# A change to a kernel

A Trainium2 kernel in raw Bass. Each change is traced through the code before it is run; then its result is given, and at the end why.

## The inputs

From the reference program:

~~~python
kernel_name = 'mk_vit_tower_cls_d1_tok_img512_r4_3752cc'
~~~

The reference program's inputs, by name, type and shape:

~~~text
x: float32 [64, 2, 104, 104]
cls_tok: float32 [1, 1, 128]
L0_tok_gamma: float32 [10, 104, 104]
L0_tok_beta: float32 [10, 104, 104]
L0_tok_W: float32 [128, 10, 8, 8]
L0_tok_b: float32 [128]
L0_attn_Wq: float32 [64, 128]
L0_attn_Wk: float32 [64, 128]
L0_attn_Wv: float32 [128, 128]
L0_attn_Wgk1: float32 [16, 128]
L0_attn_Wgk2: float32 [64, 16]
L0_attn_bgk2: float32 [64]
L0_attn_gnorm_w: float32 [32]
L0_attn_Wg: float32 [128, 128]
L0_attn_Wo: float32 [128, 128]
L0_ffn_router_w: float32 [128, 8]
L0_ffn_w1: float32 [8, 128, 512]
L0_ffn_b1: float32 [8, 512]
L0_ffn_w2: float32 [8, 512, 128]
L0_ffn_b2: float32 [8, 128]
L0_ffn_gamma: float32 [8, 128]
L0_ffn_beta: float32 [8, 128]
~~~

## The kernel

This version passes the check below. Parts that the changes do not touch are left out, as marked.

~~~python
from contextlib import ExitStack
import numpy as np
import concourse.bass as bass
from concourse import mybir
DT = mybir.dt
ALU = mybir.AluOpType
ACT = mybir.ActivationFunctionType
AX_X = mybir.AxisListType.X
F32, F16, BF16, I32, U32 = DT.float32, DT.float16, DT.bfloat16, DT.int32, DT.uint32
BATCH, CH, SIDE, PATCH, HALF = 64, 2, 104, 8, 4
GRID = SIDE // PATCH
HGRID = GRID + 1
ROWLEN = PATCH * SIDE
NSHIFT = 5
E_DIM = 128
TOK = GRID * GRID + 1
CHUNK = TOK // 2
NTOK = BATCH * TOK
GROUP = 8
NGROUP = BATCH // GROUP
MROWS, HROWS = GROUP * GRID, GROUP * HGRID
GTOK = GROUP * TOK
PAIRS = BATCH // 2
GPAIRS = GROUP // 2
PT = 2 * TOK
PTILES = -(-PT // 128)
PREST = PT - 128 * (PTILES - 1)
PCOLS = 128 * PTILES
NH, HK, HV = 4, 16, 32
NK = NH * HK
# ... lines 31 to 47 stand in the diff
N_CONCAT = float(CH * NSHIFT * SIDE * SIDE)
EPS_TOK, EPS_LN, EPS_GN, EPS_FFN = 1e-7, 1e-5, 1e-5, 1e-6
def const_layout():
    cols, at = {}, 0
# ... lines 52 to 58 stand in the diff
        at += n
    return cols, at
def const_array():
    cols, width = const_layout()
    c = np.zeros((128, width), np.float32)
    def put(name):
        a, b = cols[name]
        return c[:, a:b]
    put("ident")[:] = np.eye(128)
    wt = np.array([1 if m in (0, HGRID - 1) else 2 for m in range(HGRID)] * GROUP, np.float32)
    img_h = np.repeat(np.arange(GROUP), HGRID)
    img_m = np.concatenate([np.repeat(np.arange(GROUP), GRID), np.full(HROWS - MROWS, -1)])
    for k, img in enumerate((img_h, img_m)):
        same = (img_h[:, None] == img[None, :]).astype(np.float32)
        put("stat_all")[:HROWS, k * HROWS:(k + 1) * HROWS] = same * (1 + 2 * wt[:, None])
        put("stat_edge")[:HROWS, k * HROWS:(k + 1) * HROWS] = -same * wt[:, None]
    s = np.arange(CHUNK)
    put("causal")[:CHUNK] = s[:, None] <= s[None, :]
    r = np.arange(128)
    put("before")[:] = r[:, None] < r[None, :]
    put("eo")[:] = (r[:, None] // HK) % 2 == np.arange(2)[None, :]
    h = np.arange(128) // HV
    put("meanv")[:] = (h[:, None] == h[None, :]) / HV
    put("reset")[:] = (np.arange(TOK) % CHUNK != 0)[None, :]
    put("cls_sel")[0, :PT] = np.arange(PT) % TOK != 0
    put("cls_sel")[1, :PT] = np.arange(PT) % TOK == 0
    put("expert")[:] = np.arange(8)
    put("region")[:] = np.arange(8) * REGION
# ... lines 87 to 94 stand in the diff
def need(eng, sem, value):
    if not isinstance(value, int) or value > 0:
        eng.wait_ge(sem, value)
ARENA_WORDS = 30800
# ... lines 99 to 102 left out
class Chain:
# ... lines 104 to 107 left out
    def link(self, ins):
        self.n += 1
        ins.then_inc(self.sem, 1)
        self.eng.wait_ge(self.sem, self.base + self.n)
# ... lines 112 to 116 left out
        apart(self.eng)
MAIN_FILLS = [(0, 4), (4, 7), (7, 10), (10, 13)]
HALF_FILLS = [(0, 4), (4, 8), (8, 11), (11, 14)]
GROUP_DMAS = 2 * GROUP + 2
# ... lines 121 to 128 stand in the diff
        def sem(name):
            return ctx.enter_context(nc.semaphore(name))
        cst = sb("cst", [128, cwidth])
        def con(name, p=128):
            x, y = cols[name]
            return cst[0:p, x:y]
        ident = con("ident")
        eps = con("eps")
        h = sb("h", [128, PAIRS, PTILES, E_DIM])
        wt = sb("wt", [128, NSHIFT, E_DIM])
        bt = sb("bt", [128, PTILES, E_DIM])
        mv1, bns1 = sb("mv1", [128, PAIRS * PTILES, 2]), sb("bns1", [128, 2, PTILES, 6])
        rstd1, nb1 = sb("rstd1", [128, PAIRS * PTILES]), sb("nb1", [128, PAIRS * PTILES])
        wproj = sb("wproj", [128, 6, E_DIM])
        nbgk = sb("nbgk", [128, 1])
        gnorm = sb("gnorm", [128, 1])
        rw = sb("rw", [128, NEXP])
        arena = sb("arena", [128, ARENA_WORDS])
        class Arena:
            def __init__(self):
                self.at = 0
            def take(self, *shape, dt=F32):
                n = int(np.prod(shape))
                words = n if dt in (F32, I32, U32) else (n + 1) // 2
                v = arena[:, self.at:self.at + words]
                self.at += words
                assert self.at <= ARENA_WORDS, self.at
                if dt is not F32:
                    v = v.bitcast(dt)
                if len(shape) > 1:
                    names = " ".join(f"d{i}" for i in range(len(shape)))
                    v = v.rearrange(f"p ({names}) -> p {names}", **{f"d{i}": s for i, s in enumerate(shape)})
                return v
# ... lines 162 to 183 left out
        A1 = Arena()
# ... lines 185 to 190 left out
        decay = two(TOK)
        qd, kd = two(2, TOK), two(TOK)
        gate, l_g = two(PT), two(PT)
        val = two(4, E_DIM)
        att = A1.take(NH, 4, CHUNK)
        k_tok = A1.take(128)
        state = A1.take(128)
        o_sq, fac = (A1.take(PT) for _ in range(2))
        o_f = A1.take(PCOLS)
        rs1 = A1.take(PAIRS * PTILES)
        bns2, mv2 = A1.take(PTILES, 6), A1.take(PTILES, 2)
        rs2, rstd2, nb2 = A1.take(PTILES), A1.take(PTILES), A1.take(PTILES)
        row = [A1.take(2, PTILES, XW) for _ in range(ROWS)]
        xn2_t = A1.take(PCOLS)
        lg, mx = A1.take(PTILES, NEXP), A1.take(PTILES, 8)
        mi = A1.take(PTILES, 8, dt=U32)
        ef, oh = A1.take(PTILES, 2), A1.take(PTILES, 2, NEXP)
        om = A1.take(PTILES + 1, NEXP, dt=BF16)
        earlier_tok, same_tile = A1.take(128, dt=BF16), A1.take(128, dt=BF16)
        base, pos, pp = A1.take(NEXP), A1.take(PTILES, NEXP), A1.take(PTILES, 2, NEXP)
        slot_f, dif, edif, den = A1.take(PTILES, 2), A1.take(PTILES), A1.take(PTILES), A1.take(PTILES)
        slot_i = [A1.take(PTILES, 2, dt=I32) for _ in range(ROWS)]
        ids = A1.take(PTILES)
        cnt = A1.take(NEXP)
        cnt_all, pad_f = A1.take(NEXP), A1.take(NEXP)
# ... lines 216 to 222 stand in the diff
        b2_all, gam_all, bet_all = (A2.take(NEXP, E_DIM) for _ in range(3))
        w1_hi, w1_lo = A2.take(NEXP, FF, dt=F16), A2.take(NEXP, FF, dt=F16)
        w2_sb = A2.take(NEXP, FC, E_DIM)
        w1_raw = A2.take(NEXP, FF)
        at = A2.at
        A3 = Arena()
        A3.at = at - NEXP * FF
        x_sl = [A3.take(2, XW) for _ in range(XBUF)]
        x_hi, x_lo = [A3.take(SLOT, dt=F16) for _ in range(2)], [A3.take(SLOT, dt=F16) for _ in range(2)]
        hid = [A3.take(FC, SLOT)]
        assert A3.at <= at
        A3.at = at
        hid.append(A3.take(FC, SLOT))
        A3.at = 0
        x_b2 = [A3.take(2, E_DIM) for _ in range(2)]
        res = [A3.take(2, E_DIM) for _ in range(2)]
        nrm, scl = A3.take(2, E_DIM), A3.take(2, E_DIM)
# ... lines 240 to 255 stand in the diff
            "slots_ready rank_used lg_ready max_ready best_ready pos_ready gate_done row_copied sc0 sc1 sc2 sc3 "
# ... lines 257 to 264 stand in the diff
        x_loaded = [S["xl0"], S["xl1"]]
        SPARE[:] = [sem("passed")]
        block = ctx.enter_context(nc.Block())
        x_sl_loaded = [S[f"xs{n}"] for n in range(XBUF)]
# ... lines 269 to 275 stand in the diff
        def pairs(eng, chain, base, step):
            for p in range(PAIRS + LAST_LAG):
                def at(lag, work, *args):
                    q = p - lag
                    if 0 <= q < PAIRS:
# ... lines 281 to 285 left out
        STEADY_TILES = range(12, 12 + XBUF * ((NTILE - 12) // XBUF))
        def tiles(eng, chain, base, steps, step):
            experts, loads = [], []
            def iteration(i, u, n):
                if n == 0:
                    regs = [eng.alloc_register(name=f"expert_{len(loads)}_{r}") for r in range(2 * XBUF)]
                    loads.append(regs)
                    experts[:] = [bass.RuntimeValue.of_register_unchecked(r, min_val=0, max_val=NEXP - 1) for r in regs]
                    eng.load(regs, expert_tab[0:1, bass.ds(u, 1), :].rearrange("p o e -> p (o e)"))
                def at(lag, work, *args):
                    q = i - lag
                    if not isinstance(q, int) or 0 <= q < NTILE:
                        work(q, (n - lag) % XBUF, u + (n - lag) // XBUF, experts[XBUF + n - lag], *args)
# ... lines 299 to 303 left out
            u0 = STEADY_TILES.start // XBUF
            with eng.Fori(u0, STEADY_TILES.stop // XBUF) as u:
                for n in range(XBUF):
                    chain.start(base + (XBUF * u + (n - XBUF * u0)) * steps)
                    iteration(XBUF * u + n, u, n)
                    assert chain.n == steps, chain.n
            base += steps * len(STEADY_TILES)
            for i in range(STEADY_TILES.stop, NTILE + LAST_TILE_LAG):
                chain.start(base)
                iteration(i, i // XBUF, i % XBUF)
                base += chain.n
            return base
        def expert_sync(sp):
            sp.wait_ge(S["y_full"], PAIRS)
            sp.dma_start(w1_raw, a["L0_ffn_w1"].rearrange("e d f -> d e f")).then_inc(S["w1_loaded"], 16)
            for e in range(NEXP):
                sp.dma_start(w2_sb[:, e], a["L0_ffn_w2"][e].rearrange("(c f) n -> f c n", c=FC)).then_inc(S["fw_loaded"], 16)
            for dst, name in ((b2_all, "L0_ffn_b2"), (gam_all, "L0_ffn_gamma"), (bet_all, "L0_ffn_beta")):
                src = a[name].rearrange("(o e) n -> o e n", o=1).to_broadcast([128, NEXP, E_DIM])
                sp.dma_start(dst, src).then_inc(S["fw_loaded"], 16)
            sp.wait_ge(S["pad_ready"], 2)
            sp.dma_start(xs_dram[NEXP * REGION:NEXP * REGION + SLOT, :].rearrange("(s p) w -> p s w", s=2), pad_row)\
              .then_inc(S["pad_stored"], 16)
            sp.wait_ge(S["pad_stored"], 16)
# ... lines 328 to 336 stand in the diff
            sp.load(regs, pad_i[0:1, :])
            for r in regs:
                first = bass.RuntimeValue.of_register_unchecked(r, min_val=0, max_val=NEXP * REGION - SLOT)
                sp.dma_start(xs_dram[bass.ds(first, SLOT), :].rearrange("(s p) w -> p s w", s=2), pad_row)\
                  .then_inc(S["pad_gone"], 16)
            sp.wait_ge(S["tab_ready"], 1)
            sp.wait_ge(S["w1_split"], NEXP)
            for sc in scattered:
                sp.wait_ge(sc, 32 * PTILES * PAIRS // ROWS)
            sp.wait_ge(S["pad_gone"], 16 * NEXP)
            def load(i, n):
                need(sp, S["y_ready"], i - XBUF + 1)
                r = sp.value_load(tile_tab[0:1, bass.ds(i, 1)], min_val=0, max_val=NEXP * REGION)
                sp.dma_start(x_sl[n], xs_dram[bass.ds(r, SLOT), :].rearrange("(s p) w -> p s w", s=2))\
# ... lines 351 to 369 stand in the diff
            sp.wait_ge(S["z_prep"], 1)
            n = 0
            def load(dst, src):
                nonlocal n
                n += 1
                sp.dma_start(dst, src).then_inc(S["w_loaded"], 16)
# ... lines 376 to 391 left out
            def load_group(g, par):
                need(sp, S["xmn_done"], g - 1)
                need(sp, S["xhn_done"], g - 1)
# ... lines 395 to 418 left out
        def _(pool):
# ... lines 420 to 433 left out
            def after(name, pair, each=1, part=1):
                if pair < PAIRS:
                    pool.wait_ge(S[name], each * pair + part)
            def scatter(p, n):
# ... lines 438 to 440 left out
                for t in range(PTILES):
                    rows = 128 if t < PTILES - 1 else PREST
                    for k in range(2):
# ... lines 444 to 452 left out
                            after("pos_ready", p + 1)
                        pool.indirect_dma_start(
                            xs_dram, bass.IndirectOffsetOnAxis(ap=slot_i[n][0:rows, t, k:k + 1], axis=0),
# ... lines 456 to 462 stand in the diff
            pool.wait_ge(S["pad_gone"], 16 * NEXP)
            def with_bias(i, n, u, e):
                pool.wait_ge(x_sl_loaded[n], 16 * u + 16)
                need(pool, S["t_ready"], i - 1)
                apart(pool)
# ... lines 468 to 485 stand in the diff
            pe.wait_ge(S["w_loaded"], 16 * N_WLOADS)
            pe.wait_ge(S["small_loaded"], 16 * N_SMALL)
            T, D = S["t_prep"], S["d_prep"]
            for s in range(NSHIFT):
                ins = pe.transpose(ps[s // 4][:, 128 * (s % 4):128 * (s % 4) + 128], wn[:, s, :], ident)
            ins.then_inc(T, 1)
            for k in range(2):
                pe.wait_ge(D, 2 + k + 1)
                for j in range(GRID):
                    ins = pe.transpose(ps[2 + 2 * k + j // 7][:, 65 * (j % 7):65 * (j % 7) + 65],
                                       gbp[k][0:65, j].rearrange("r a b -> r (a b)"), ident[0:65, 0:65])
                ins.then_inc(T, 1)
            for n, (w, rows) in enumerate(((0, NK), (1, NK), (3, 128), (4, 128))):
                ins = pe.transpose(ps[6][:, 128 * n:128 * n + rows], wn2[0:rows, w, :], ident[0:rows, 0:rows])
            ins.then_inc(T, 1)
            pe.transpose(ps[7][:, 0:128], wn2[:, 5, :], ident)
            pe.transpose(ps[7][:, 384:384 + NEXP * FC], b1_n[0:NEXP * FC, :], ident[0:NEXP * FC, 0:NEXP * FC])
            pe.transpose(ps[7][0:16, 128:128 + NK], wn2[0:NK, 2, 0:16], ident[0:NK, 0:NK]).then_inc(T, 1)
# ... lines 504 to 515 left out
            def transpose_fill(g, par, k):
                if k == 0:
                    pe.wait_ge(S["xmn_done"], g + 1)
                if k == 4:
                    pe.wait_ge(S["xhn_done"], g + 1)
# ... lines 521 to 525 left out
                ins.then_inc(S["tr_full"], 1)
            def y_tiles(g, par, k):
                if k == 0:
                    pe.wait_ge(S["tr_free"], 8 * g + 8)
                for j in range(2 * k, 2 * k + 2):
# ... lines 531 to 537 left out
                    if t == PTILES - 1:
                        ins.then_inc(S["y_full"], 1)
            def stats(g):
# ... lines 541 to 550 left out
                ins.then_inc(S["stat_ps"], 1)
# ... lines 552 to 570 left out
            def front_transpose(p, par):
                pe.wait_ge(S["xn_ready"], PTILES * p + PTILES)
# ... lines 573 to 575 left out
                ins.then_inc(S["xnt_ps"], 1)
            def project_decays(p, par):
                pe.wait_ge(S["xnt_sb"], p + 1)
# ... lines 579 to 583 left out
                ins.then_inc(S["qk_ps"], 1)
            def project_g(p, par):
                pe.wait_ge(S["xnt_sb"], p + 1)
                pe.matmul(ps[0][:, 0:PT], wproj[:, 3, :], xn_t, start=True, stop=True).then_inc(S["g_ps"], 1)
            def values(p, par):
# ... lines 589 to 592 left out
                ins.then_inc(S["v_ps"], 1)
# ... lines 594 to 606 left out
            def keys(p, par):
                pe.wait_ge(S["qk_ready"], 3 * p + 3)
                need(pe, S["state_ready"], p)
                pe.transpose(ps[6][0:CHUNK, 0:128], kd[par][:, chunk(0)], ident).then_inc(S["kt_ps"], 1)
# ... lines 611 to 618 left out
            def outputs(p, par):
# ... lines 620 to 635 left out
                carried(0).then_inc(S["carry_ps"], 1)
                for c in (1, 0, 2):
                    within(c)
                pe.wait_ge(S["carry_ps"], p + 1)
                carried(1)
                within(3).then_inc(S["o_ps"], 1)
            def mean_squares(p, par):
                pe.wait_ge(S["sq_ready"], p + 1)
                need(pe, S["h1_ready"], p)
                pe.matmul(ps[5][:, 0:PT], con("meanv"), o_sq, start=True, stop=True).then_inc(S["ms_ps"], 1)
# ... lines 646 to 663 left out
            def ranks(p, par):
# ... lines 665 to 668 left out
                for t in range(PTILES):
                    rows = 128 if t < PTILES - 1 else PREST
                    later = om[0:rows, t:t + 1, :].to_broadcast([rows, PTILES - t, NEXP])
                    pe.matmul(ps[7][:, RANKS + NEXP * (t + 1):end], same_tile[0:rows, :], later, start=False, stop=False,
# ... lines 673 to 688 left out
                at(0, scores, 0)
                at(3, route_transpose)
            pairs(pe, Chain(pe, None), 0, iteration)
            pe.wait_ge(S["cnt_ready"], 1)
# ... lines 693 to 699 stand in the diff
            copies = []
            def own(e):
                copies.append(pe.alloc_register(name=f"expert_copy_{len(copies)}"))
                pe.reg_mov(copies[-1], e)
                return bass.RuntimeValue.of_register_unchecked(copies[-1], min_val=0, max_val=NEXP - 1)
            def slots_transpose(i, n, u, e):
                pe.wait_ge(x_sl_loaded[n], 16 * u + 16)
                need(pe, S["xlo_ready"], i - 1)
                for k in range(2):
                    ins = pe.transpose(ps[n % 2][:, 128 * k:128 * k + 128], x_sl[n][:, k, 0:E_DIM], ident)
                ins.then_inc(S["xt_ps"], 1)
            def hidden(i, n, u, e):
# ... lines 712 to 714 left out
                need(pe, S["h_ready"], 4 * (i - 2) + 2)
                for c in range(FC):
                    if c == 2:
                        need(pe, S["h_ready"], 4 * (i - 2) + 4)
                    o = ps[2 + 2 * m + c // 2][:, SLOT * (c % 2):SLOT * (c % 2) + SLOT]
                    f = slice(128 * c, 128 * c + 128)
                    hi = w1_hi[:, bass.ds(e, 1), f].rearrange("p o f -> p (o f)")
                    lo = w1_lo[:, bass.ds(e, 1), f].rearrange("p o f -> p (o f)")
                    pe.matmul(o, hi, x_hi[m], start=True, stop=False)
                    pe.matmul(o, hi, x_lo[m], start=False, stop=False)
                    pe.matmul(o, lo, x_hi[m], start=False, stop=True).then_inc(S["h_ps"], 1)
            def second_layer(i, n, u, e):
                m = n % 2
                e = own(e)
                pe.wait_ge(S["h_ready"], 4 * i + 4)
# ... lines 730 to 735 left out
                ins.then_inc(S["w2_ps"], 1)
# ... lines 737 to 742 left out
        def _(dve):
# ... lines 744 to 763 left out
            dve.tensor_copy(bet_t[:, :, TOK:PT], bet_t[:, :, 0:TOK]).then_inc(D, 1)
# ... lines 765 to 767 left out
            dve.tensor_scalar(wproj[:, 0, 0:NK], ps[6][:, 0:NK], HK ** -0.5, None, ALU.mult).then_inc(D, 1)
# ... lines 769 to 772 left out
            dve.tensor_scalar(wproj[:, 5, :], ps[7][:, 0:128], gnorm[:, 0:1], None, ALU.mult).then_inc(S["dch"], 1)
            dve.tensor_scalar(nbgk[:, :], nbgk[:, :], -1.0, None, ALU.mult).then_inc(S["dch"], 1)
# ... lines 775 to 781 left out
            def stats_sums(g, par, u):
# ... lines 783 to 791 left out
                dve.tensor_reduce(st[0:HROWS, 0:1], xh[par][0:HROWS, :], AX_X, ALU.add).then_inc(S["dsum_done"], 1)
            def stats_small(g):
                dve.wait_ge(S["stat_ps"], g + 1)
# ... lines 795 to 798 left out
                dve.tensor_tensor(st[0:HROWS, 10:12], m[:, :, 1], st[0:HROWS, 8:10], ALU.subtract).then_inc(S["var_done"], 1)
            def normalise(g, par):
                m = st[0:HROWS, 4:8].rearrange("r (k a) -> r k a", k=2)
                dve.wait_ge(S["rstd0_done"], g + 1)
                dve.scalar_tensor_tensor(st[0:HROWS, 16:18], m[:, :, 0], -1.0, st[0:HROWS, 14:16],
                                         ALU.mult, ALU.mult).then_inc(S["nb_done"], 1)
                dve.wait_ge(S["nb_done"], g + 1)
                need(dve, S["tr_full"], 8 * g - 4)
                dve.tensor_scalar(xmn[0:MROWS], xm[par][0:MROWS, :].rearrange("r (cp j q) -> r j cp q", j=GRID, q=PATCH), st[0:MROWS, 15:16], st[0:MROWS, 17:18],
                                  ALU.mult, ALU.add).then_inc(S["xmn_done"], 1)
            def normalise_edges(g):
                need(dve, S["tr_full"], 8 * g)
                dve.tensor_scalar(xhn[0:HROWS, 0:HGRID:HGRID - 1], xe[0:HROWS], st[0:HROWS, 14:15], st[0:HROWS, 16:17],
                                  ALU.mult, ALU.add).then_inc(S["xen_done"], 1)
            def scale_fill(g, par, k):
                dve.wait_ge(S["tr_full"], 8 * g + k + 1)
                if k == 0:
                    need(dve, S["y_full"], GPAIRS * (g - 1))
                def put(s, j0, j1, src):
                    dst = gx[par][:, s, :, 1:TOK].rearrange("p b (i j) -> p b i j", i=GRID)[:, :, :, j0:j1]
                    gm = gam_t[:, s, :, j0:j1].unsqueeze(1).to_broadcast([128, GROUP, GRID, j1 - j0])
                    return dve.tensor_tensor(dst, src, gm, ALU.mult)
                if k < 4:
                    j0, j1 = MAIN_FILLS[k]
                    v = ps[k][:, 0:MROWS * (j1 - j0)].rearrange("p (j b i) -> p b i j", b=GROUP, i=GRID)
                    put(0, j0, j1, v).then_inc(S["tr_free"], 1)
# ... lines 825 to 827 left out
                for s in range(1, NSHIFT):
# ... lines 829 to 832 left out
                    ins.then_inc(S["tr_free"] if s == NSHIFT - 1 else S["dch"], 1)
                    ch.n += s < NSHIFT - 1
            def tokens_out(g, k):
                dve.wait_ge(S["y_full"], GPAIRS * g + k + 1)
                src = ps[TOKEN_BANKS[k]][:, 0:PCOLS].rearrange("p (t n) -> p t n", t=PTILES)
                hp = h[:, bass.ds(GPAIRS * g + k, 1), :, :].rearrange("p o t n -> p (o t) n")
                dve.tensor_tensor(hp, src, bt[:, :, :], ALU.add).then_inc(S["h_added"], 1)
            def ln1_stats(g, k):
# ... lines 841 to 850 left out
                ins.then_inc(S["ln1_stats"], 1)
# ... lines 852 to 885 left out
            dve.wait_ge(S["ln1_rstd"], 1)
            dve.scalar_tensor_tensor(nb1[:, :], mv1[:, :, 0], -1.0, rstd1[:, :], ALU.mult, ALU.mult).then_inc(S["nb1_ready"], 1)
# ... lines 888 to 899 left out
            def ln2_shift(p, par):
                dve.wait_ge(S["ln2_rstd"], p + 1)
                dve.scalar_tensor_tensor(nb2, mv2[:, :, 0], -1.0, rstd2, ALU.mult, ALU.mult).then_inc(S["nb2_ready"], 1)
            def scan(p, par):
                dve.wait_ge(S["l_ready"], p + 1)
                need(dve, S["e_ready"], 2 * p)
                dve.tensor_tensor_scan(cum, con("reset"), l_dk, 0.0, ALU.mult, ALU.add).then_inc(S["scan_done"], 1)
            def decayed(p, par):
                dve.wait_ge(S["e_ready"], 2 * p + 2)
                dve.wait_ge(S["qk_ps"], p + 1)
                need(dve, S["o_ps"], p - 1)
                for n in range(2):
                    dve.scalar_tensor_tensor(qd[par][:, n, :], ps[1][:, TOK:2 * TOK], con("eo")[:, n:n + 1], decay[par],
                                             ALU.mult, ALU.mult).then_inc(S["qk_ready"], 1)
                dve.tensor_tensor(kd[par], ps[1][:, 2 * TOK:3 * TOK], grow, ALU.mult).then_inc(S["qk_ready"], 1)
            def masked(p, par, n):
# ... lines 916 to 921 left out
                dve.tensor_tensor(dst, src, mask, ALU.mult).then_inc(S["att_ready"], 1)
            def gated(p, par):
                dve.wait_ge(S["sq_ready"], p + 1)
                need(dve, S["ao_ps"], p)
                dve.tensor_tensor(o_f[:, 0:PT], ps[4][:, 0:PT], gate[par], ALU.mult).then_inc(S["og_ready"], 1)
            def log_factor(p, par):
                dve.wait_ge(S["lms_ready"], p + 1)
                dve.wait_ge(S["g_ready"], p + 1)
                dve.scalar_tensor_tensor(fac, fac, -0.5, l_g[par], ALU.mult, ALU.subtract).then_inc(S["u_ready"], 1)
            def factored(p, par):
                dve.wait_ge(S["fac_ready"], p + 1)
                dve.wait_ge(S["og_ready"], p + 1)
                dve.tensor_tensor(o_f[:, 0:PT], o_f[:, 0:PT], fac, ALU.mult).then_inc(S["o_ready"], 1)
            def residual(p, par):
                dve.wait_ge(S["ao_ps"], p + 1)
                hp = h[:, bass.ds(p, 1), :, :].rearrange("p o c n -> p (o c n)")
                dve.tensor_tensor(hp, hp, ps[5][:, 0:PCOLS], ALU.add).then_inc(S["h1_ready"], 1)
            def lower_weights(p, par):
                if p < NEXP // 2:
                    for e in (2 * p, 2 * p + 1):
                        dve.wait_ge(S["w1_upper"], e + 1)
                        dve.scalar_tensor_tensor(w1_lo[:, e], w1_raw[:, e], W_SCALE, w1_hi[:, e],
                                                 ALU.mult, ALU.subtract).then_inc(S["w1_split"], 1)
# ... lines 945 to 965 left out
            def one_hot(p, par):
                dve.wait_ge(S["best_ready"], p + 1)
                ch.link(dve.tensor_copy(ef[:], mi[:, :, 0:2]))
                x0, x1 = cols["expert"]
                ex = cst[:, x0:x1].unsqueeze(1).to_broadcast([128, 2 * PTILES, NEXP])
                ef3 = ef[:].rearrange("p c k -> p (c k)").unsqueeze(2).to_broadcast([128, 2 * PTILES, NEXP])
                ch.link(dve.tensor_tensor(oh[:].rearrange("p c k e -> p (c k) e"), ex, ef3, ALU.is_equal))
                dve.tensor_tensor(om[:, 0:PTILES], oh[:, :, 0], oh[:, :, 1], ALU.add).then_inc(S["om_ready"], 1)
            def positions(p, par):
                dve.wait_ge(S["rk_ps"], p + 1)
                dve.wait_ge(S["edif_ready"], p + 1)
                need(dve, scattered[p % ROWS], 32 * PTILES * (p // ROWS))
                b4 = base[:, :].unsqueeze(1).to_broadcast([128, PTILES, NEXP])
                rk = ps[7][:, RANKS:RANKS + NEXP * PTILES].rearrange("p (c e) -> p c e", c=PTILES)
                ch.step(dve.tensor_tensor(pos[:], rk, b4, ALU.add))
                ch.step(dve.tensor_scalar(den[:, :], edif[:, :], 1.0, None, ALU.add))
                dve.tensor_copy(row[p % ROWS][:, 0, :, 129], ids[:, :]).then_inc(S["pos_ready"], 1)
            def gates(p, par):
                dve.wait_ge(S["pos_ready"], p + 1)
                p4 = pos[:].unsqueeze(2).to_broadcast([128, PTILES, 2, NEXP])
# ... lines 986 to 997 stand in the diff
                at(1, decayed)
                at(5, gates)
                at(5, place)
# ... lines 1001 to 1014 left out
                at(1, masked, 3)
                at(3, lower_weights)
            ch.start(dbase)
# ... lines 1018 to 1023 stand in the diff
            ch.link(dve.tensor_copy(same_tile, con("one_row")))
            dbase = pairs(dve, ch, dbase + ch.n, iteration)
            ch.start(dbase)
            dve.tensor_tensor(cnt[:, :], base[:, :], con("region"), ALU.subtract).then_inc(S["cnt_ready"], 1)
            dve.wait_ge(S["cnt_ps"], 1)
            ch.link(dve.tensor_copy(cnt_all, ps[0][:, 0:NEXP]))
            ch.link(dve.tensor_tensor(pad_f[0:1, :], cnt_all[0:1, :], con("region", 1), ALU.add))
            dve.tensor_copy(pad_i[0:1, :], pad_f[0:1, :]).then_inc(S["pad_first"], 1)
            c1 = cnt_all[:, :].unsqueeze(2).to_broadcast([128, NEXP, 43])
            k1 = con("tiles_k").unsqueeze(1).to_broadcast([128, NEXP, 43])
            ch.link(dve.tensor_tensor(more, c1, k1, ALU.is_gt))
            ch.link(dve.tensor_reduce(ntiles[:, :], more, AX_X, ALU.add))
# ... lines 1036 to 1041 stand in the diff
            ch.link(dve.tensor_reduce(tab_f[:, 1:2], skipped, AX_X, ALU.add))
            ch.link(dve.scalar_tensor_tensor(tab_f[:, 1:2], tile_no, float(SLOT), tab_f[:, 1:2], ALU.mult, ALU.add))
            ch.link(dve.tensor_scalar(tab_f[:, 1:2], tab_f[:, 1:2], float(NEXP * REGION), None, ALU.min))
            dve.tensor_scalar(tab_f[:, 0:1], tab_f[:, 0:1], float(NEXP - 1), None, ALU.min).then_inc(S["tab_f_ready"], 1)
            ch.link(dve.memset(expert_tab[:, :, :], 0))
            dve.wait_ge(S["tab_ps"], 1)
# ... lines 1048 to 1053 stand in the diff
            dve.wait_ge(S["pad_gone"], 16 * NEXP)
            dve.wait_ge(S["fw_loaded"], 16 * (NEXP + 3))
            def lower_half(i, n, u, e):
                m = n % 2
                dve.wait_ge(S["xhi_ready"], i + 1)
                need(dve, S["h_ps"], 4 * (i - 1))
                dve.tensor_tensor(x_lo[m], ps[m][:, 0:SLOT], x_hi[m], ALU.subtract).then_inc(S["xlo_ready"], 1)
            def sums(i, n, u, e):
                m = n % 2
                dve.wait_ge(S["w2_ps"], i + 1)
                dve.wait_ge(S["xb_ready"], i + 1)
                need(dve, S["norm_ready"], i - 1)
                dve.tensor_tensor(res[m], ps[6 + m][:, 0:SLOT].rearrange("p (k n) -> p k n", k=2), x_b2[m],
                                  ALU.add).then_inc(S["t_ready"], 1)
            def tile_stats(i, n, u, e):
                dve.wait_ge(S["t_ready"], i + 1)
                need(dve, S["rstd3_stats"], i)
                ch.step(dve.bn_stats(bns3[:, 0], res[n % 2][:, 0, :]))
                dve.bn_stats(bns3[:, 1], res[n % 2][:, 1, :]).then_inc(S["bns3_ready"], 1)
            def tile_moments(i, n, u, e):
# ... lines 1074 to 1077 left out
                dve.bn_aggr(mv3[:, 1], bns3[:, 1]).then_inc(S["rstd3_stats"], 1)
            def gated_rstd(i, n, u, e):
                dve.wait_ge(S["rstd3_ready"], i + 1)
                dve.tensor_tensor(rg3, rstd3, x_sl[n][:, :, E_DIM], ALU.mult).then_inc(S["gate_ready"], 1)
            def tile_norm(i, n, u, e):
                dve.wait_ge(S["gate_ready"], i + 1)
                need(dve, S["scl_ready"], i)
                for k in range(2):
                    ins = dve.tensor_scalar(nrm[:, k, :], res[n % 2][:, k, :], mv3[:, k, 0:1], rg3[:, k:k + 1],
                                            ALU.subtract, ALU.mult)
# ... lines 1088 to 1090 left out
            def scaled(i, n, u, e):
                dve.wait_ge(S["norm_ready"], i + 1)
                need(dve, S["y_ready"], i)
                gm = gam_all[:, bass.ds(e, 1), :].to_broadcast([128, 2, E_DIM])
                dve.tensor_tensor(scl, nrm, gm, ALU.mult).then_inc(S["scl_ready"], 1)
# ... lines 1096 to 1102 stand in the diff
                    ins = dve.scalar_tensor_tensor(y_sl[n % 2][:, k, :], be, g[:, k:k + 1], scl[:, k, :],
                                                   ALU.mult, ALU.add)
                    if k == 0:
                        ch.step(ins)
                ins.then_inc(S["y_ready"], 1)
            def tile_iteration(at):
                at(1, lower_half)
                at(5, scaled)
                at(4, tile_moments)
                at(5, shifted)
                at(3, sums)
                at(4, gated_rstd)
# ... lines 1115 to 1127 stand in the diff
            act.wait_ge(S["c_loaded"], 16)
            act.wait_ge(S["z_prep"], 1)
            act.wait_ge(S["prep_done"], 1)
            def stats_squares(g, par, u, base):
                act.wait_ge(x_loaded[par], 16 * GROUP_DMAS * (u + 1))
                need(act, S["stat_ps"], g)
# ... lines 1134 to 1139 left out
            def rstd(g, base):
                act.wait_ge(S["var_done"], g + 1)
                act.activation(st[0:HROWS, 12:14], st[0:HROWS, 10:12], ACT.Ln, bias=eps[0:HROWS, 0:1]).then_inc(S["ach"], 1)
                act.wait_ge(S["ach"], base + 2)
                act.activation(st[0:HROWS, 14:16], st[0:HROWS, 12:14], ACT.Exp, scale=-0.5).then_inc(S["rstd0_done"], 1)
            def normalise(g, par):
                act.wait_ge(S["nb_done"], g + 1)
                need(act, S["tr_full"], 8 * g)
                mid = xh[par][0:HROWS, :].rearrange("r (cp w) -> r cp w", w=SIDE)[:, :, HALF:SIDE - HALF]
                act.activation(xhn[0:HROWS, 1:GRID], mid.rearrange("r cp (n q) -> r n cp q", q=PATCH), ACT.Identity, bias=st[0:HROWS, 16:17],
                               scale=st[0:HROWS, 14:15]).then_inc(S["xhn_done"], 1)
# ... lines 1151 to 1183 left out
            def second_rows(p, par):
                act.wait_ge(S["xn2_ready"], PTILES * p + PTILES)
                act.activation(row[p % ROWS][:, 1, :, 0:128], row[p % ROWS][:, 0, :, 0:128], ACT.Copy).then_inc(S["row_copied"], 1)
# ... lines 1187 to 1192 left out
            def log_decay(p, par):
                act.wait_ge(S["qk_ps"], p + 1)
                need(act, S["scan_done"], p)
                ach.link(act.activation(e_dk, ps[1][:, 0:TOK], ACT.Exp, bias=nbgk[:, 0:1], scale=-1.0))
                act.activation(l_dk, e_dk, ACT.Ln, bias=eps[:, 4:5]).then_inc(S["l_ready"], 1)
            def decays(p, par):
# ... lines 1199 to 1201 left out
                act.activation(decay[par], cum, ACT.Exp, scale=eps[:, 5:6]).then_inc(S["e_ready"], 1)
                act.activation(grow, cum, ACT.Exp, scale=eps[:, 6:7]).then_inc(S["e_ready"], 1)
# ... lines 1204 to 1206 left out
            def log_gate(p, par):
# ... lines 1208 to 1210 left out
                act.activation(l_g[par], e_gk, ACT.Ln, bias=eps[:, 4:5]).then_inc(S["g_ready"], 1)
# ... lines 1212 to 1222 left out
            def squares(p, par):
                act.wait_ge(S["o_ps"], p + 1)
                need(act, S["ms_ps"], p)
                act.activation(o_sq, ps[4][:, 0:PT], ACT.Square).then_inc(S["sq_ready"], 1)
            def log_mean_squares(p, par):
                act.wait_ge(S["ms_ps"], p + 1)
                need(act, S["o_ready"], p)
                act.activation(fac, ps[5][:, 0:PT], ACT.Ln, bias=eps[:, 2:3]).then_inc(S["lms_ready"], 1)
# ... lines 1231 to 1261 left out
            act.wait_ge(S["ln1_stats"], PAIRS)
            ach.start(2 * NGROUP)
            ach.link(act.activation(rs1, mv1[:, :, 1], ACT.Ln, bias=eps[:, 1:2]))
            act.activation(rstd1[:, :], rs1, ACT.Exp, scale=-0.5).then_inc(S["ln1_rstd"], 1)
# ... lines 1266 to 1269 left out
            def upper_half(i, n, u, e):
                m = n % 2
                act.wait_ge(S["xt_ps"], i + 1)
                need(act, S["h_ps"], 4 * (i - 1))
                act.activation(x_hi[m], ps[m][:, 0:SLOT], ACT.Copy).then_inc(S["xhi_ready"], 1)
            def relu(i, n, u, e, chunks):
                m = n % 2
                if 0 in chunks:
                    need(act, S["w2_ps"], i - 1)
                for c in chunks:
                    act.wait_ge(S["h_ps"], 4 * i + c + 2 - c % 2)
                    act.activation(hid[m][:, c, :], ps[2 + 2 * m + c // 2][:, SLOT * (c % 2):SLOT * (c % 2) + SLOT],
                                   ACT.Relu, bias=b1_t[:, bass.ds(e * FC + c, 1)], scale=1.0 / W_SCALE)\
                       .then_inc(S["h_ready"], 1)
            def tile_rstd(i, n, u, e):
                act.wait_ge(S["rstd3_stats"], i + 1)
                need(act, S["gate_ready"], i)
                ach.link(act.activation(ln3, mv3[:, :, 1], ACT.Ln, bias=eps[:, 3:4]))
                act.activation(rstd3, ln3, ACT.Exp, scale=-0.5).then_inc(S["rstd3_ready"], 1)
            def tile_iteration(at):
                at(2, relu, (3,))
                at(4, tile_rstd)
                at(1, relu, (0, 1))
# ... lines 1293 to 1304 stand in the diff
_INPUTS = [
    "x", "cls_tok", "L0_tok_gamma", "L0_tok_beta", "L0_tok_W", "L0_tok_b", "L0_attn_Wq", "L0_attn_Wk", "L0_attn_Wv",
    "L0_attn_Wgk1", "L0_attn_Wgk2", "L0_attn_bgk2", "L0_attn_gnorm_w", "L0_attn_Wg", "L0_attn_Wo", "L0_ffn_router_w",
    "L0_ffn_w1", "L0_ffn_b1", "L0_ffn_w2", "L0_ffn_b2", "L0_ffn_gamma", "L0_ffn_beta",
]
def kernel(**inputs):
    import concourse.bacc as bacc
    from concourse.bass_utils import run_bass_kernel_spmd
    nc = bacc.Bacc("TRN2", target_bir_lowering=False, num_devices=1)
    arrays, aps = {}, {}
    for name in _INPUTS + ["consts"]:
# ... lines 1316 to 1322 stand in the diff
~~~

## The check

Each version is built for the chip and then run in the instruction-level simulator with its race detector on. The run must end, and the outputs must be finite and agree with the reference within bounds. A version can fail by a data race, a semaphore race, a deadlock, NaN or inf, wrong values, a read of memory that it has not written, or a refusal by the build. The simulator fills memory that was never written with NaN and refuses most reads of bytes that still belong to an earlier tile.

## Change 1, to the kernel above

~~~diff
--- before.py
+++ after.py
@@ -31,17 +31,14 @@
 ROWS = 4
 NEXP, FF = 8, 512
 FC = FF // 128
-YBUF = 8
-PART_ROWS = NTOK // 128
-SUM_ROWS = 5
-NSUM = PART_ROWS // SUM_ROWS
+YBUF = 2
 XBUF = 6
 SLOT = 256
 REGION = NTOK + SLOT
 NTILE = (2 * NTOK + NEXP * (SLOT - 1)) // SLOT
 NTILE += NTILE % 2
 XW = 130
-PAD_ID = 2 * NTOK
+OUT_ROWS = NTOK + SLOT
 LAST_TILE_LAG = 5
 NBLOCK = -(-(NTILE + LAST_TILE_LAG) // XBUF)
 W_SCALE = 256.0
@@ -52,7 +49,7 @@
     for name, n in (
         ("ident", 128), ("stat_all", 2 * HROWS), ("stat_edge", 2 * HROWS), ("causal", CHUNK),
         ("eo", 2), ("meanv", 128), ("before", 128), ("reset", TOK),
-        ("cls_sel", PCOLS), ("expert", 8), ("region", 8), ("eps", 8), ("tokid", PTILES), ("slotid", 2),
+        ("cls_sel", PCOLS), ("expert", 8), ("region", 8), ("eps", 8), ("tokid", PTILES), ("slotid", 2), ("gone", 2),
         ("tiles_k", 43), ("one_row", 128),
     ):
         cols[name] = (at, at + n)
@@ -87,8 +84,10 @@
     put("eps")[:, 0:5] = [EPS_TOK, EPS_LN, EPS_GN, EPS_FFN, 1.0]
     put("eps")[:, 5] = -1 / 16
     put("eps")[:, 6] = 1 / 16
-    put("tokid")[:] = 2 * (r[:, None] + 128 * np.arange(PTILES)[None, :])
+    put("tokid")[:] = r[:, None] + 128 * np.arange(PTILES)[None, :]
     put("slotid")[:] = np.arange(128)[:, None] + 128 * np.arange(2)[None, :]
+    put("gone")[:, 0] = 32 * (r > 0)
+    put("gone")[:, 1] = np.maximum(16 + 32 * ((r - 1) // YBUF), 16)
     put("tiles_k")[:] = SLOT * np.arange(43)
     put("one_row")[:] = 1
     return c
@@ -121,8 +120,6 @@
 def build(nc, a, out_rows):
     cols, cwidth = const_layout()
     xs_dram = nc.dram_tensor("x_slots", (NEXP * REGION + SLOT, XW), F32, kind="Internal").ap()
-    h1_dram = nc.dram_tensor("h1_rows", (NTOK, E_DIM), F32, kind="Internal").ap()
-    y_dram = nc.dram_tensor("y_tokens", (2 * NTOK, E_DIM), F32, kind="Internal").ap()
     with ExitStack() as ctx:
         def sb(name, shape, dt=F32):
             return ctx.enter_context(nc.sbuf_tensor(name, shape, dt))
@@ -216,7 +213,7 @@
         pad_i = A1.take(NEXP, dt=I32)
         pad_row = A1.take(2, XW)
         more, ntiles, tile_end, skip = A1.take(NEXP, 43), A1.take(NEXP), A1.take(NEXP), A1.take(NEXP)
-        past, skipped, tab_f = A1.take(NEXP), A1.take(NEXP), A1.take(2)
+        past, skipped, tab_f = A1.take(NEXP), A1.take(NEXP), A1.take(3)
         assert A1.at <= PHASE1_WORDS, A1.at
         A2 = Arena()
         A2.at = PHASE1_WORDS
@@ -240,16 +237,15 @@
         y_sl = [A3.take(2, E_DIM) for _ in range(2)]
         bns3, mv3, ln3, rstd3, rg3 = (A3.take(2, 6), A3.take(2, 2), A3.take(2), A3.take(2), A3.take(2))
         y_id = [A3.take(2, dt=I32) for _ in range(2)]
-        y_tok = [A3.take(SUM_ROWS, 2, E_DIM) for _ in range(YBUF)]
-        h1_rows = h[:, :, :, :].rearrange("p a c n -> p (a c n)")[:, 0:PART_ROWS * E_DIM]
         assert A3.at <= PHASE1_WORDS
         tile_tab = sb("tile_tab", [1, XBUF * NBLOCK], I32)
+        gone_tab = sb("gone_tab", [1, XBUF * NBLOCK], I32)
         expert_tab = sb("expert_tab", [1, NBLOCK, 2 * XBUF], I32)
         b1_t = sb("b1_t", [128, NEXP * FC])
         ps = [ctx.enter_context(nc.psum_tensor(f"ps{i}", [128, 512], F32)) for i in range(8)]
         names = (
             "c_loaded z_prep w_loaded small_loaded prep_done xl0 xl1 edge_done dsum_done asum_done "
-            "stat_ps var_done h_out h1_stored h1_loaded ln1_stats ln1_rstd xn_ready xnt_ps xnt_sb qk_ps carry_ps g_ps v_ps "
+            "stat_ps var_done h1_stored ln1_stats ln1_rstd xn_ready xnt_ps xnt_sb qk_ps carry_ps g_ps v_ps "
             "l_ready scan_done e_ready g_copied g_ready v_ready qk_ready sc_ps att_ready kt_ps kt_ready "
             "st_ps state_ready o_ps sq_ready ms_ps lms_ready u_ready fac_ready o_ready ao_ps h1_ready "
             "ln2_stats ln2_rstd xn2_ready xn2t_ps xn2t_sb lg_ps om_ready dif_ready edif_ready rk_ps "
@@ -257,8 +253,8 @@
             "base_ready og_ready nb1_ready nb2_ready w1_loaded fw_loaded w1_upper w1_split "
             "cnt_ready cnt_ps tab_f_ready tab_ps pad_first pad_ready tab_ready pad_gone pad_stored xs0 "
             "xs1 xs2 xs3 xs4 xs5 norm_ready scl_ready gate_ready bns3_ready xt_ps xhi_ready xlo_ready "
-            "h_ps h_ready w2_ps xb_ready t_ready rstd3_stats rstd3_ready y_ready yg0 yg1 yl0 yl1 yl2 yl3 "
-            "yl4 yl5 yl6 yl7 sum_ready rstd0_done nb_done xmn_done xhn_done tr_full tr_free y_full "
+            "h_ps h_ready w2_ps xb_ready t_ready rstd3_stats rstd3_ready y_ready yg0 yg1 "
+            "rstd0_done nb_done xmn_done xhn_done tr_full tr_free y_full "
             "h_added dch ach pch t_prep d_prep xen_done "
         ).split()
         S = {n: sem(n) for n in names}
@@ -269,7 +265,6 @@
         scattered = [S[f"sc{n}"] for n in range(ROWS)]
         y_gone = [S["yg0"], S["yg1"]]
         TOKEN_BANKS = (4, 5, 7, 4)
-        y_loaded = [S[f"yl{n}"] for n in range(YBUF)]
         LAST_LAG = 5
         LOGITS = PCOLS
         RANKS = LOGITS + NEXP * PTILES
@@ -328,9 +323,9 @@
             with sp.Fori(0, PAIRS) as p:
                 sp.wait_ge(S["h1_ready"], p + 1)
                 full = 128 * (PTILES - 1)
-                sp.dma_start(h1_dram[bass.ds(p * PT, full), :].rearrange("(c r) n -> r c n", r=128),
+                sp.dma_start(out_rows[bass.ds(p * PT, full), :].rearrange("(c r) n -> r c n", r=128),
                              h[:, bass.ds(p, 1), 0:PTILES - 1, :].rearrange("p o c n -> p (o c) n")).then_inc(S["h1_stored"], 16)
-                sp.dma_start(h1_dram[bass.ds(p * PT + full, PREST), :],
+                sp.dma_start(out_rows[bass.ds(p * PT + full, PREST), :],
                              h[0:PREST, bass.ds(p, 1), PTILES - 1, :].rearrange("p o n -> p (o n)")).then_inc(S["h1_stored"], 16)
             sp.wait_ge(S["pad_first"], 1)
             regs = [sp.alloc_register(name=f"pad_first_{e}") for e in range(NEXP)]
@@ -351,19 +346,11 @@
                   .then_inc(x_sl_loaded[n], 16)
             for n in range(XBUF):
                 load(n, n)
-            sp.wait_ge(S["h1_stored"], 32 * PAIRS)
-            sp.dma_start(h1_rows, h1_dram.rearrange("(p j) n -> p (j n)", p=128)).then_inc(S["h1_loaded"], 16)
             with sp.Fori(1, NTILE // XBUF) as u:
                 for n in range(XBUF):
                     load(XBUF * u + n, n)
             for i in range(NTILE // XBUF * XBUF, NTILE):
                 load(i, i % XBUF)
-            for gone in y_gone:
-                sp.wait_ge(gone, 32 * (NTILE // 2))
-            y_part = y_dram.rearrange("(p j k) n -> p j k n", p=128, k=2)
-            for c in range(NSUM):
-                need(sp, S["sum_ready"], 2 * (c - YBUF + 1))
-                sp.dma_start(y_tok[c % YBUF], y_part[:, SUM_ROWS * c:SUM_ROWS * c + SUM_ROWS]).then_inc(y_loaded[c % YBUF], 16)
         @block.sync
         def _(sp):
             sp.dma_start(cst[:], a["consts"]).then_inc(S["c_loaded"], 16)
@@ -456,7 +443,9 @@
                             row[n][0:rows, k, t, :], None).then_inc(scattered[n], 16)
             pool.wait_ge(S["base_ready"], 1)
             pool.memset(pad_row[:, :, 0:129], 0.0).then_inc(S["pad_ready"], 1)
-            pool.memset(pad_row[:, :, 129:130], float(PAD_ID)).then_inc(S["pad_ready"], 1)
+            pool.wait_ge(S["pad_ready"], 2)
+            for m in range(YBUF):
+                pool.dma_start(out_rows[NTOK + 128 * m:NTOK + 128 * m + 128, :], pad_row[:, m, 0:E_DIM]).then_inc(y_gone[m], 16)
             for p in range(PAIRS):
                 scatter(p, p % ROWS)
             pool.wait_ge(S["fw_loaded"], 16 * (NEXP + 3))
@@ -468,18 +457,25 @@
                 b2 = b2_all[:, bass.ds(e, 1), :].to_broadcast([128, 2, E_DIM])
                 pool.tensor_tensor(x_b2[n % 2], x_sl[n][:, :, 0:E_DIM], b2, ALU.add).then_inc(S["xb_ready"], 1)
             def scatter_y(i, n, u, e):
+                gone = pool.value_load(gone_tab[0:1, bass.ds(i, 1)], min_val=16, max_val=16 + 32 * (NTILE // YBUF))
                 pool.wait_ge(S["y_ready"], i + 1)
+                pool.wait_ge(y_gone[(n - 1) % YBUF], gone)
                 apart(pool)
                 for k in range(2):
                     pool.indirect_dma_start(
-                        y_dram, bass.IndirectOffsetOnAxis(ap=y_id[n % 2][:, k:k + 1], axis=0),
-                        y_sl[n % 2][:, k, :], None, bounds_check=2 * NTOK - 1, oob_is_err=False,
-                    ).then_inc(y_gone[n % 2], 16)
+                        out_rows, bass.IndirectOffsetOnAxis(ap=y_id[n % 2][:, k:k + 1], axis=0),
+                        y_sl[n % 2][:, k, :], None, compute_op=ALU.add,
+                    ).then_inc(y_gone[n % YBUF], 16)
             def tile_iteration(at):
                 at(1, with_bias)
                 at(5, scatter_y)
             pool.wait_ge(S["tab_ready"], 1)
+            pool.wait_ge(S["h1_stored"], 32 * PAIRS)
+            for gone in y_gone:
+                pool.wait_ge(gone, 16)
             tiles(pool, Chain(pool, None), 0, 0, tile_iteration)
+            for gone in y_gone:
+                pool.wait_ge(gone, 16 + 32 * (NTILE // YBUF))
         @block.tensor
         def _(pe):
             pe.wait_ge(S["c_loaded"], 16)
@@ -693,7 +689,8 @@
             pe.matmul(ps[0][:, 0:NEXP], con("one_row", 1), cnt[0:1, :], start=True, stop=True).then_inc(S["cnt_ps"], 1)
             pe.wait_ge(S["tab_f_ready"], 1)
             pe.transpose(ps[1][0:1, 0:128], tab_f[:, 0:1], ident)
-            pe.transpose(ps[1][0:1, 128:256], tab_f[:, 1:2], ident).then_inc(S["tab_ps"], 1)
+            pe.transpose(ps[1][0:1, 128:256], tab_f[:, 1:2], ident)
+            pe.transpose(ps[1][0:1, 256:384], tab_f[:, 2:3], ident).then_inc(S["tab_ps"], 1)
             pe.wait_ge(S["tab_ready"], 1)
             pe.wait_ge(S["w1_split"], NEXP)
             pe.wait_ge(S["fw_loaded"], 16 * (NEXP + 3))
@@ -986,12 +983,12 @@
                 ch.step(dve.tensor_tensor(pp[:], oh[:], p4, ALU.mult))
                 dve.tensor_tensor(base[:, :], base[:, :], ps[7][:, RANKS + NEXP * PTILES:RANKS + NEXP * (PTILES + 1)], ALU.add).then_inc(S["rank_used"], 1)
                 ch.step(dve.reciprocal(row[p % ROWS][:, 0, :, 128], den[:, :]))
-                dve.tensor_scalar(row[p % ROWS][:, 1, :, 129], ids[:, :], 1.0, None, ALU.add).then_inc(S["gate_done"], 1)
+                dve.tensor_copy(row[p % ROWS][:, 1, :, 129], ids[:, :]).then_inc(S["gate_done"], 1)
             def place(p, par):
                 dve.wait_ge(S["gate_done"], p + 1)
                 ch.step(dve.tensor_reduce(slot_f[:], pp[:], AX_X, ALU.add))
                 ch.step(dve.tensor_tensor(row[p % ROWS][:, 1, :, 128], row[p % ROWS][:, 0, :, 128], edif[:, :], ALU.mult))
-                ch.link(dve.tensor_scalar(ids[:, :], ids[:, :], float(2 * PT), None, ALU.add))
+                ch.link(dve.tensor_scalar(ids[:, :], ids[:, :], float(PT), None, ALU.add))
                 dve.tensor_copy(slot_i[p % ROWS][:], slot_f[:]).then_inc(S["slots_ready"], 1)
             def iteration(at):
                 at(5, positions)
@@ -1018,6 +1015,7 @@
             ch.link(dve.tensor_copy(base[:, :], con("region")))
             ch.link(dve.memset(om[:, PTILES:PTILES + 1], 0.0))
             ch.link(dve.memset(o_f[:, PT:PCOLS], 0.0))
+            dve.tensor_scalar(pad_row[:, :, 129], con("slotid"), float(NTOK), None, ALU.add).then_inc(S["pad_ready"], 1)
             dve.tensor_copy(ids[:, :], con("tokid")).then_inc(S["base_ready"], 1)
             dve.wait_ge(S["base_ready"], 1)
             ch.link(dve.tensor_copy(earlier_tok, con("before")))
@@ -1036,6 +1034,9 @@
             ch.link(dve.tensor_tensor_scan(tile_end[:, :], con("one_row")[:, 0:NEXP], ntiles[:, :], 0.0, ALU.mult, ALU.add))
             ch.link(dve.tensor_scalar(skip[:, :], ntiles[:, :], -float(SLOT), float(REGION), ALU.mult, ALU.add))
             tile_no = con("slotid")[:, 0:1]
+            ch.link(dve.tensor_scalar(past, tile_end[:, :], tile_no, None, ALU.is_equal))
+            ch.link(dve.tensor_reduce(tab_f[:, 2:3], past, AX_X, ALU.max))
+            ch.link(dve.scalar_tensor_tensor(tab_f[:, 2:3], tab_f[:, 2:3], con("gone")[:, 0:1], con("gone")[:, 1:2], ALU.mult, ALU.add))
             ch.link(dve.tensor_scalar(past, tile_end[:, :], tile_no, None, ALU.is_le))
             ch.link(dve.tensor_tensor(skipped, past, skip[:, :], ALU.mult))
             ch.link(dve.tensor_reduce(tab_f[:, 0:1], past, AX_X, ALU.add))
@@ -1048,6 +1049,7 @@
             by_block = ps[1][0:1, 0:XBUF * NBLOCK].rearrange("p (u n) -> p u n", n=XBUF)
             ch.link(dve.tensor_copy(expert_tab[:, :, XBUF:2 * XBUF], by_block))
             ch.link(dve.tensor_copy(expert_tab[:, 1:NBLOCK, 0:XBUF], by_block[:, 0:NBLOCK - 1, :]))
+            ch.link(dve.tensor_copy(gone_tab[:, :], ps[1][0:1, 256:256 + XBUF * NBLOCK]))
             dve.tensor_copy(tile_tab[:, :], ps[1][0:1, 128:128 + XBUF * NBLOCK]).then_inc(S["tab_ready"], 1)
             dbase += ch.n
             dve.wait_ge(S["tab_ready"], 1)
@@ -1096,7 +1098,7 @@
             def shifted(i, n, u, e):
                 g = x_sl[n][:, :, E_DIM]
                 dve.wait_ge(S["scl_ready"], i + 1)
-                need(dve, y_gone[n % 2], 32 * (XBUF // 2 * u + n // 2))
+                dve.wait_ge(y_gone[n % YBUF], 16 + 32 * (XBUF // YBUF * u + n // YBUF))
                 ch.step(dve.tensor_copy(y_id[n % 2], x_sl[n][:, :, E_DIM + 1]))
                 be = bet_all[:, bass.ds(e, 1), :].rearrange("p o n -> p (o n)")
                 for k in range(2):
@@ -1115,13 +1117,6 @@
                 at(4, tile_norm)
                 at(3, tile_stats)
             dbase = tiles(dve, ch, dbase, DVE_TILE, tile_iteration)
-            dve.wait_ge(S["h1_loaded"], 16)
-            for c in range(NSUM):
-                dve.wait_ge(y_loaded[c % YBUF], 16 * (c // YBUF) + 16)
-                rows = h1_rows[:, SUM_ROWS * E_DIM * c:SUM_ROWS * E_DIM * (c + 1)].rearrange("p (j n) -> p j n", n=E_DIM)
-                for k in range(2):
-                    dve.tensor_tensor(rows, rows, y_tok[c % YBUF][:, :, k, :], ALU.add).then_inc(S["sum_ready"], 1)
-                    dve.wait_ge(S["sum_ready"], 2 * c + k + 1)
         @block.scalar
         def _(act):
             act.preload_act_table_set("natural_log_exp_and_others")
@@ -1293,12 +1288,6 @@
                 at(0, upper_half)
                 at(1, relu, (2,))
             abase = tiles(act, ach, abase, 1, tile_iteration)
-            out_part = out_rows.rearrange("(p j) n -> p (j n)", p=128)
-            for c in range(NSUM):
-                act.wait_ge(S["sum_ready"], 2 * c + 2)
-                part = slice(SUM_ROWS * E_DIM * c, SUM_ROWS * E_DIM * (c + 1))
-                act.dma_start(out_part[:, part], h1_rows[:, part]).then_inc(S["h_out"], 16)
-            act.wait_ge(S["h_out"], 16 * NSUM)
 DVE_TILE = 5
 N_WLOADS = 1 + 10 + 2 + 2 + 6
 N_SMALL = 3 + NH
@@ -1316,7 +1305,7 @@
         arr = const_array() if name == "consts" else np.ascontiguousarray(inputs[name])
         arrays[name + "_in"] = arr
         aps[name] = nc.dram_tensor(name + "_in", arr.shape, DT.from_np(arr.dtype), kind="ExternalInput").ap()
-    out = nc.dram_tensor("out", (NTOK, E_DIM), F32, kind="ExternalOutput").ap()
+    out = nc.dram_tensor("out", (OUT_ROWS, E_DIM), F32, kind="ExternalOutput").ap()
     build(nc, aps, out)
     r = run_bass_kernel_spmd(nc, [arrays], core_ids=[0])
-    return r.results[0]["out"].reshape(BATCH, TOK, E_DIM)
+    return r.results[0]["out"][:NTOK].reshape(BATCH, TOK, E_DIM)
~~~

### Trace

1. The diff, hunk by hunk.
- Constants: `YBUF` 8 to 2, `OUT_ROWS = NTOK + SLOT`; part and sum constants and `PAD_ID` go.
- Const table: a two-column `gone`; `tokid` loses its factor 2.
- DRAM: `h1_dram` and `y_dram` go.
- SBUF: `tab_f` 2 to 3 words; `y_tok` and `h1_rows` go; `gone_tab` [1, 102] I32 is new.
- Semaphores: `h_out`, `h1_loaded`, `yl*`, `sum_ready` go.
- SP: `h` rows go straight to `out_rows`; the final loads go.
- Pool: pad rows zeroed by two DMAs; `scatter_y` becomes an accumulating scatter with a table-driven wait; a final wait is added.
- PE: a third table transpose into `ps[1]` columns 256 to 383.
- DVE: ids without the +1, step `PT`; pad ids; `gone` column; `gone_tab` copy; new `shifted` wait; sum loop removed.
- ACT: output DMAs removed. Host: output sliced to `[:NTOK]`.

2. Sizes. TOK = 170, NTOK = 10880, PT = 340, NTILE = (21760 + 2040)//256 = 92, NBLOCK = ceil(97/6) = 17, table length 102. `ps[1][0:1, 256:358]` lies inside the 128 transposed columns. `tab_f` grows by one word per partition; the value of `PHASE1_WORDS` is left out, so that assertion cannot be totalled. A3 only shrinks.

3. Ids. Pair p, row r, tile t gets r + 128t + 340p. Both choices carry the same id; `positions` writes k=0 and `gates` writes k=1 before `place` adds `PT`, since `place` waits on `gate_done`. The largest real id is 10879. Pad ids are 10880 + p + 128s, up to 11135, inside 11136 rows. Removing the bounds check admits nothing outside.

4. Who fills `pad_row`? DVE writes column 129 and increments `pad_ready`; Pool writes 0:129 after `base_ready` and increments it. Pool and SP wait for 2, which needs both writes. The DMAs reading 0:128 start after that. Could phase-two tiles overwrite `pad_row` early? Pool waits for 16 on both `y_gone` before `tiles`; `with_bias` follows, and `sums`, the first DVE writer in the low region, needs `xb_ready`. Closed for these source bytes.

5. Is the output base present before an add? Each pair makes two h stores, 32 increments; Pool waits `h1_stored >= 32 * PAIRS`, the full total. Pad zeroing is waited for by `pool.wait_ge(gone, 16)`. The Trainium skill says an accumulating DMA must wait for an earlier DMA's full semaphore; both bases satisfy it.

6. DVE side of `y_gone`. Tile 0 waits for 16 on gone[0], tile 1 for 16 on gone[1], tile 2 for 48 on gone[0], tile 90 for 16 + 32·45 = 1456, tile 91 for 1456 on gone[1]. Those values mean tile i-2 has landed completely, so `y_sl` and `y_id` are free. The next increments on that semaphore come only after `y_ready` of tile i, hence no partial count meets this wait.

7. Pool side. Column 1 is 16 + 32·((i-1)//2), at least 16; column 0 adds 32 when i equals some `tile_end`. Tile 1: base 16, already met. Tile 2: base 16 on gone[1]; at a boundary 48, tile 1 complete. Tile 91: base 16 + 32·45 = 1456 on gone[0], boundary 1488. That equals the `value_load` maximum 16 + 32·46. A nonboundary wait was already met when tile i-1 passed `shifted`; a boundary wait is the full total issued. No increment is interchangeable in either case. Tile 0 has column 0 zero even with an empty first expert.

8. Can two adds hit one token together? Tiles up to i-2 are complete by step 6. Tiles i-1 and i overlap only within one expert, where each token occurs once. At an expert change the boundary wait closes the pair. The two scatters of one tile use different slots, hence different ids. A pad run begins at the count and covers 256 slots with distinct ids; the next tile is a boundary.

9. What about tiles beyond the last expert? Their table row is clamped by `float(NEXP * REGION), None, ALU.min`, so each loads the same 256 pad rows. With T real tiles, tile T is a boundary but T+1 is not. Tile T+1 waits only for tile T-1, so both can add into rows 10880 to 11135. T lies between 85 and 92; typical counts give about 89, so two or more such tiles are likely. The Trainium skill warns that such additions may be lost.

10. What is added there? x is 0 and gate is 0, so `rg3` is 0, `scl` is 0 and the beta term is 0. The epsilon keeps the reciprocal root finite. Any lost add leaves zero, and the host drops those rows. No value damage follows. The overlap remains an unordered pair in DRAM; whether it is reported depends on how the detector treats indirect destinations. The existing scatters to `xs_dram` of the last four pairs and SP's pad stores have no mutual wait in the printed lines, but touch distinct rows, so they exclude only a whole-tensor treatment. This suspicion stays open.

11. Table construction. `past` is written by `is_equal`, reduced by max, scaled, then rewritten by `is_le`; every step is `ch.link`, so each read follows a completed write. Scalars are [128,1] columns, in1 is [128,1], all fp32 in SBUF. `tab_f_ready` comes last, and PE transposes after it. `gone_tab` is linked before `tab_ready`, and Pool waits `tab_ready` before its first `value_load`. Values up to about 1650 convert exactly to int.

12. Engine rules. An accumulating DMA belongs to GpSimd by the Trainium skill, and Pool issues it. Source and destination are both fp32. The index has one entry per partition, unique within a DMA.

13. Progress. Pool's wait for `h1_stored` depends on SP, whose pair loop depends on `pad_ready` and `h1_ready`, both supplied before Pool's tile loop. Scatter i needs tile i-1, already issued. DVE tile i needs tile i-2, issued at an earlier Pool iteration. No cycle appears. The removed SP, DVE and ACT tails leave no waiter on deleted semaphores.

14. End of run. Even and odd tiles number 46 each; Pool waits for 1488 on both semaphores, so every add lands before the end.

15. Weighing. The riskiest access is the accumulating scatter; for real tokens it is closed by `pool.wait_ge(y_gone[(n - 1) % YBUF], gone)` with step 6. The only fault candidate is the zero-on-zero overlap of trailing pad tiles, harmless in value but possibly a reported data race. The forecast leans narrowly to a pass, with a data race as the alternative.

Verdict before the run: it passes the check (chance of passing: 60 in 100).

### Result

The version failed with a data race.

~~~text
RaceCondition: Single-core race (core 0)
READ(out) without proper synchronization with prior op WRITE(out) that updates yg0 to 1440, but this READ only waited on yg0 >= 1424. Both are SDMA packets (numbered per (queue, engine) ring, over the whole run, in the order their producers registered them): prior is packet #377 on SWDGE queue 0 (qPoolDynamic) engine 0; current is packet #379 on SWDGE queue 0 (qPoolDynamic) engine 0: same ring (engine 0), but no packet from #377 up to (not including) #379 carries DMB, and a bit on the later packet itself orders nothing before it. Remedy: DMB on the earlier packet (or one between them) if the p [cut]
Prior Instruction I-2151 :  PL DMACopy out=[dt.float32@out_set:[[128, 11136], [1, 128]]] in=[dt.float32@arena_set+1536:[[30800, 128], [1, 128]], dt.int32@arena_set+2070:[[30800, 128], [1, 1]], R[Pool_last_index_2149]] queue=qPoolDynamic mode=Copy oob_is_err=True cce_op=AluOpType.add single_packet=False ant_dge_precooked=False  update:S[yg0]+=16
Current Instruction I-2169 :  PL DMACopy out=[dt.float32@out_set:[[128, 11136], [1, 128]]] in=[dt.float32@arena_set+1792:[[30800, 128], [1, 128]], dt.int32@arena_set+2072:[[30800, 128], [1, 1]], R[Pool_last_index_2167]] queue=qPoolDynamic mode=Copy oob_is_err=True cce_op=AluOpType.add single_packet=False ant_dge_precooked=False  update:S[yg1]+=16
~~~

## Trying a fix

Step 9 found this fault. `yg0` 1440 is 16 + 32·44 + 16, the first scatter of tile 88; tile 89's first scatter, updating `yg1`, waited only for 1424. Both hit the trailing pad rows. The message is cut within its remedy. Every trailing tile needs the boundary wait.

~~~diff
--- before.py
+++ after.py
@@ -1036,4 +1036,5 @@
             tile_no = con("slotid")[:, 0:1]
             ch.link(dve.tensor_scalar(past, tile_end[:, :], tile_no, None, ALU.is_equal))
+            ch.link(dve.tensor_scalar(past[:, NEXP - 1:NEXP], tile_end[:, NEXP - 1:NEXP], tile_no, None, ALU.is_le))
             ch.link(dve.tensor_reduce(tab_f[:, 2:3], past, AX_X, ALU.max))
             ch.link(dve.scalar_tensor_tensor(tab_f[:, 2:3], tab_f[:, 2:3], con("gone")[:, 0:1], con("gone")[:, 1:2], ALU.mult, ALU.add))
~~~

The last column of `past` becomes 1 for every tile at or past the total, so tile 89 waits for 1456 on `yg0`, both scatters of tile 88; tiles 90 and 91 wait likewise. Tile 91's value is 1488, within the `value_load` maximum. The extra instruction is linked and counted in `ch.n`, takes no space, and each wait needs only scatters already issued. The remaining risk is a different race that this one hid. Chance of passing: 90 in 100.

The patched version passed the check.

The run confirms the cure: trailing tiles now wait for the tile before them, which orders the reported pair, though the patched version was not run on a chip. It gives up the overlap between the scatters of neighbouring trailing tiles, while real tiles within one expert keep theirs and the accumulating scatter stays. The printed lines show no other place to mend.

## Why change 1 failed

The rule comes from the DMA page of the Trainium skill: an accumulating DMA reads its destination and writes it later, so it waits for the semaphore of an earlier DMA on the same bytes.

Before the change, pad slots carried `PAD_ID = 2 * NTOK`, and `bounds_check=2 * NTOK - 1, oob_is_err=False` dropped them. Each real slot had its own row of `y_dram`, so no two scatters met.

On a chip an add could be lost, but each addend is zero (`pad_row[:, :, 0:129]` zeroes data and gate) and the rows lie beyond `[:NTOK]`. By the code only the checker objects; a chip run is not run.

The trace in hindsight. Step 9 found the exact kind of pair: tile T waits in full, tile T+1 does not, and both add to rows 10880 to 11135. Step 10 showed that the values survive, then left the report to "how the detector treats indirect destinations", and step 15 leaned to a pass on that.

The check names a data race as a failure in itself, whatever the values. Step 10 already held the evidence: the `xs_dram` scatters and SP's pad stores pass on distinct rows, which counts against whole-tensor treatment but does nothing for trailing tiles, whose rows are identical. The rule on accumulating DMAs, cited in step 9, makes no exception for zero addends.

Step 8's "the next tile is a boundary" is true of the first tile after a pad run but does not close the later trailing tiles. The patched version makes each of those a boundary too. The counts in steps 6 and 7 hold.

To carry over. When a table-driven wait orders accumulating scatters, run it for the filler tiles past the last real one as well, and count an unordered overlap on identical rows as a data race even if it adds zero to rows that are dropped.
